# A change to a kernel

A Trainium2 kernel in raw Bass. Each change is traced through the code before it is run; then its result is given, and at the end why.

## The inputs

From the reference program:

~~~python
kernel_name = 'mk_cond_seq_d4_seqx_r8_e497c7'
~~~

The reference program's inputs, by name, type and shape:

~~~text
x: float32 [4, 256, 128]
cond_1024: float32 [4, 128]
mask_BxSxSx11_ik0: int32 [4, 256, 256, 11]
L0_cond_W_mod: float32 [128, 768]
L0_cond_b_mod: float32 [768]
L0_cond_W_qkv: float32 [128, 3072]
L0_cond_W_out: float32 [1024, 128]
L0_cond_b_out: float32 [128]
L0_cond_W1: float32 [128, 512]
L0_cond_b1: float32 [512]
L0_cond_W2: float32 [512, 128]
L0_cond_b2: float32 [128]
L1_cond_W_self: float32 [128, 256]
L1_cond_b_self: float32 [128]
L1_cond_w_bias: float32 [11]
L1_cond_b_bias: float32 []
L1_cond_Wq: float32 [2, 128, 128]
L1_cond_bq: float32 [2, 128]
L1_cond_Wk: float32 [2, 128, 128]
L1_cond_bk: float32 [2, 128]
L1_cond_Wout: float32 [2, 16, 8, 128]
L1_cond_bout: float32 [2, 128]
L2_cond_ln_g: float32 [128]
L2_cond_ln_b: float32 [128]
L2_cond_Wg: float32 [128, 128]
L2_cond_bg: float32 [128]
L2_cond_Wb: float32 [128, 128]
L2_cond_bb: float32 [128]
L2_cond_Wqkv: float32 [384, 128]
L2_cond_bqkv: float32 [384]
L2_cond_Wp: float32 [128, 128]
L2_cond_bp: float32 [128]
L2_cond_W1: float32 [512, 128]
L2_cond_b1: float32 [512]
L2_cond_W2: float32 [128, 512]
L2_cond_b2: float32 [128]
L3_cond_Wqkv: float32 [128, 384]
L3_cond_Wproj: float32 [128, 128]
L3_cond_bproj: float32 [128]
L3_cond_W1: float32 [128, 512]
L3_cond_b1: float32 [512]
L3_cond_W2: float32 [512, 128]
L3_cond_b2: float32 [128]
L3_cond_g1: float32 [128]
L3_cond_be1: float32 [128]
L3_cond_g2: float32 [128]
L3_cond_be2: float32 [128]
L3_cond_Wada: float32 [128, 768]
L3_cond_bada: float32 [768]
~~~

## The kernel

This version passes the check below. Parts that the changes do not touch are left out, as marked.

~~~python
import math
from contextlib import ExitStack
import concourse.bass as bass
from concourse import mybir
ALU = mybir.AluOpType
ACT = mybir.ActivationFunctionType
AX_X = mybir.AxisListType.X
F32 = mybir.dt.float32
BF16 = mybir.dt.bfloat16
I32 = mybir.dt.int32
B, T, D = 4, 256, 128
ROOMS = 2
H_ROOMS = 3
NT = T // 128
H = 16
DH0 = 64
DH = D // H
# ... lines 18 to 29 left out
def columns(widths):
    at, out = 0, {}
    for name, n in widths.items():
        out[name] = (at, at + n)
        at += n
    return out, at
W0_AT, W0_N = columns(W0_COLS)
W1_AT, W1_N = columns(W1_COLS)
W2_AT, W2_N = columns(W2_COLS)
W3_AT, W3_N = columns(W3_COLS)
VEC_AT, VEC_N = columns(VEC_COLS)
(SC0A, SH0A, G0A, GB0A, SC0B, SH0B, G0B, GB0B, SC2, SH2, G2, GB2,
 SC3A, SH3A, G3A, GB3A, SC3B, SH3B, G3B, GB3B) = range(20)
MODS = 20
GH = 4
GROUPS = H // GH
ST_LAG = GH + 2
PV_LAG = ST_LAG + 2
O_LAG = PV_LAG + 1
STEPS = H + O_LAG + 1
PT_RING = 3
STACK_ROWS = 9 * DH
W_PARTS = 4
SHIFT_ROW = 96
PT_LATE_RING = PT_RING + 4
SUM_RING = 4
PV_GROUP = {0: 2, 2: 4, 3: 4}
EXP_LN_SET = "natural_log_exp_and_others"
# ... lines 58 to 64 stand in the diff
L1_MASK, L1_MAX, L1_EXP, L1_SUM = 1, 2, 3, 4
L1_WEIGHTS, L1_TURN, L1_COPY = [4, 5, 8, 10], [5, 7, 10, 12], [6, 8, 11, 13]
L1_Y, L1_ADD = [9, 14], [10, 15]
L1_TICKS = L1_ADD[-1] + 1
ATTENTIONS = [(layer, b) for layer in (0, 2, 3) for b in range(B)]
HEAVY = [phase for layer, b in ATTENTIONS for phase in ([("gv", b)] if layer == 0 else []) + [("attention", layer, b)]]
FEEDS = {"0b": ("mlp", 0), "2a": ("qkv", 2), "3a": ("qkv", 3), "3b": ("mlp", 3)}
NEEDS = {"0b": ("project", 0), "2a": ("layer1",), "2b": ("project", 2), "3a": ("norm", "2b"), "3b": ("project", 3)}
def urgency(phase):
    name, *args = phase
    if name == "norm" and args[0] == "0a":
        return 0 if args[1] < ROOMS else 4
    if name in ("project", "norm") and args[0] != "3b":
        return {"project": 1, "2b": 2, "2a": 3, "3a": 3, "0b": 5}[name if name == "project" else args[0]]
    return {"edges": 6, "late mods": 7, "layer1": 5, "norm": 8, "qkv": 9, "mlp": 9}[name]
LIGHT = sorted([("late mods",)] + [(name, b) for name in ("edges", "layer1") for b in range(B)]
               + [("norm", name, b) for name in ("0a", "0b", "2a", "2b", "3a", "3b") for b in range(B)]
               + [("project", *a) for a in ATTENTIONS] + [("qkv", layer, b) for layer in (2, 3) for b in range(B)]
# ... lines 83 to 89 stand in the diff
STACK_TICKS = 12
EXTRA_EVERY = 4
U_BASE = {a: H * n for n, a in enumerate(ATTENTIONS)}
G_BASE = {a: GROUPS * n for n, a in enumerate(ATTENTIONS)}
O_BASE = {a: sum(H // HEADS_PER_O[x[0]] for x in ATTENTIONS[:n]) for n, a in enumerate(ATTENTIONS)}
FIRST_LATE = B * H
FIRST_LATE_G = B * GROUPS
def pt_slot(u):
    return u % PT_RING if u < FIRST_LATE else (u - FIRST_LATE + PT_RING) % PT_LATE_RING
def pt_before(u):
    return next((v for v in range(u - 1, -1, -1) if pt_slot(v) == pt_slot(u)), None)
SIDE = [("edges", b) for b in range(B)] + [("layer1", b) for b in range(B)]
def mT_step_of(layer, group):
    return GH * (group + 1) - (layer == 0)
SCORE_TICKS = 2 * H - 1
EDGE_TICKS = 24
def schedule():
    order, ticks, ended = [], {}, {}
    step = 0
    def tick(phase):
        order[-1][phase in LIGHT].append(phase)
        ticks[phase] = ticks.get(phase, 0) + 1
        if ticks[phase] == TICKS[phase[0]]:
            ended[phase] = step
    def can_start(phase):
        name, *args = phase
        if name == "gv":
            return ("norm", "0a", *args) in ended
# ... lines 118 to 157 left out
    while len(ended) < len(HEAVY) + len(LIGHT):
        order.append(([], []))
        last = None
        for phase in HEAVY:
            if phase not in ended and (phase in ticks or (can_start(phase) and (
                    last is None or last[0] == "gv" or ticks.get(last, 0) > SCORE_TICKS))):
                tick(phase)
            last = phase
# ... lines 166 to 236 left out
def o_at(layer, i):
    v, n = i - O_LAG, HEADS_PER_O[layer]
    return v // n if 0 <= v < H and v % n == n - 1 else None
def work_plan():
# ... lines 241 to 272 left out
    def qkv(layer, b):
        plan.append(("qk", layer, b))
# ... lines 275 to 284 left out
def cond_seq_kernel(nc, x_t, adj, w0, wqk0, w1, w2, w3, wp2, wproj3, vecs, rows, out_t):
    with ExitStack() as ctx:
        def sb(name, shape, dt=F32):
            return ctx.enter_context(nc.sbuf_tensor(name, shape, dt))
        def sem(name):
            return ctx.enter_context(nc.semaphore(name))
# ... lines 291 to 329 left out
        rest = room3[:, :, 3 * T:5 * T].rearrange("p r (s t) -> p r s t", s=2)
        oT = sb("oT", [128, ROOMS, 8, T])
        vpad = sb("vpad", [128, H_ROOMS, NT, H, 32])
        adj_s = sb("adj_s", [128, ROOMS, 2, NT, NG * NL], I32)
        hL = sb("hL", [128, T])
        stats = sb("stats", [128, NT, 6])
        mv = sb("mv", [128, NT, 2])
        lnv = sb("lnv", [128, NT])
        rstd = sb("rstd", [128, NT])
        xn = sb("xn", [128, NT, 128])
        room5 = sb("room5", [128, FC * T])
        ff = room5[:, :].rearrange("p (c t) -> p c t", c=FC)
        vbd = room5[:, 0:2 * D].rearrange("p (d c n) -> p d c n", d=2, c=4)
        wT = sb("wT", [128, 2, 4 * D])
        q1T = sb("q1T", [128, 2, T])
        kbd = sb("kbd", [128, 2, H * NG])
        sfT = sb("sfT", [128, T])
        sfb = sb("sfb", [128, T])
        sfrep = sb("sfrep", [128, 4, 32])
        nz = sb("nz", [1, T])
        cond1 = sb("cond1", [128, 2, NT * NG])
        vb1 = sb("vb1", [128, 2, NT * NG])
        room4 = sb("room4", [128, L1_UNITS * H * NG])
        aff = room4[:, :].rearrange("p (i h m) -> p i h m", i=L1_UNITS, h=H)
        adj_w = room4[:, 0:2 * NT * NG * NL].rearrange("p (d i l) -> p d i l", d=2, l=NL)
        negm = sb("negm", [128, 2, NT + 1, GH])
        m2 = sb("m2", [128, 2, NT, 128], BF16)
        mT = sb("mT", [128, 2, T], BF16)
# ... lines 358 to 364 stand in the diff
        wgt = sb("wgt", [128, 2, H, 32])
        psum = ctx.enter_context(nc.psum_tensor("psum", [128, 8, 512], F32))
        S_BANK, ST_BANK, O_BANK, W_BANK = 0, 2, 4, 6
        scratch = nc.dram_tensor("scratch", [ROOMS, 2, PARTS, DH, H * T], BF16).ap()
        vec_in = sem("vec_in")
        mod_in = sem("mod_in")
        wqk_in = sem("wqk_in")
        weights_in = sem("weights_in")
        w0_in = sem("w0_in")
        wbias_in = sem("wbias_in")
        x_loaded = [sem(f"x_loaded{b}") for b in range(B)]
        pads_zero = sem("pads_zero")
        consts = sem("consts")
        consts_step = sem("consts_step")
        more_step = sem("more_step")
        more_consts = sem("more_consts")
        act_exp_c = sem("act_exp_c")
        silu_ready = sem("silu_ready")
        setup_step = sem("setup_step")
        mods_full = sem("mods_full")
        mods_ready = sem("mods_ready")
        w_full = sem("w_full")
        w_by_act = sem("w_by_act")
        w_by_dve = sem("w_by_dve")
        def col(at, name, i=0, n=1):
            return vec[:, VEC_AT[name][0] + i:VEC_AT[name][0] + i + n]
        pads_in = sem("pads_in")
        late_step = sem("late_step")
# ... lines 393 to 431 left out
        lnsum_ready = sem("lnsum_ready")
        rden_ready = sem("rden_ready")
        o_done = sem("o_done")
# ... lines 435 to 453 left out
        def bank(key):
            return psum[:, W_BANK + W_BANK_OF[key], :]
# ... lines 456 to 463 left out
        def s_bank(*key):
            return psum[:, S_BANK + S_BANK_OF[key], :]
# ... lines 466 to 479 left out
        with nc.Block() as block:
            @block.sync
            def _(sp):
# ... lines 483 to 507 left out
                for src, dst in ((wp2, wpad[2]), (wproj3, wpad[3])):
                    by_j = src.rearrange("(g j d) n -> j d g n", g=4, j=4)
                    for j in range(4):
                        sp.dma_start(dst[32 * j:32 * j + DH, :, :], by_j[j]).then_inc(pads_in, 16)
                for a, (_, layer, b) in enumerate(QKVS):
# ... lines 513 to 521 left out
                    for half in range(2):
# ... lines 523 to 527 left out
                        for p in range(PARTS):
                            sp.wait_ge(part_in_dram[p], 16 * 2 * (a + 1))
                            copies = scratch[r, 0, p, :, at:at + H * T // 2].unsqueeze(0).broadcast_to([PARTS, DH, H * T // 2])
# ... lines 531 to 543 left out
            def _(pool):
# ... lines 545 to 556 left out
                def attention(layer, b):
                    for i in range(STEPS):
                        yield
                        if 0 <= i - ST_LAG < H and layer == 0:
# ... lines 561 to 564 left out
                            nc.gpsimd.tensor_tensor(pairsum[:, u % SUM_RING, :], pt[:, pt_slot(u), 0:T],
                                                    pt[:, pt_slot(u), T:2 * T], ALU.add
# ... lines 567 to 598 left out
                def layer1(b):
# ... lines 600 to 602 left out
                    for tick in range(L1_TICKS):
# ... lines 604 to 620 left out
                        if tick in L1_WEIGHTS:
# ... lines 622 to 625 left out
                            nc.gpsimd.tensor_tensor(wgt[:, w % 2, :, 0:NG], aff[:, w],
                                                    arec[:, w, :].unsqueeze(2).broadcast_to([128, H, NG]),
                                                    ALU.mult).then_inc(wgt_ready, 1)
# ... lines 629 to 669 left out
                step(nc.gpsimd.affine_select(out=mask1[:], in_=mask1[:], compare_op=ALU.is_ge, fill=0.0, base=0,
                                             pattern=[[-DH, H], [0, NG]], channel_multiplier=1))
                step(nc.gpsimd.affine_select(out=mask1[:], in_=mask1[:], compare_op=ALU.is_ge, fill=0.0, base=DH - 1,
                                             pattern=[[DH, H], [0, NG]], channel_multiplier=-1))
                by_head = mask2[:, :].rearrange("p (h g) -> p h g", g=DH)
                step(nc.gpsimd.memset(mask2[:], 1.0))
                step(nc.gpsimd.affine_select(out=by_head, in_=by_head, compare_op=ALU.is_ge, fill=0.0, base=0,
                                             pattern=[[-32, 4], [0, DH]], channel_multiplier=1))
                step(nc.gpsimd.affine_select(out=by_head, in_=by_head, compare_op=ALU.is_ge, fill=0.0, base=31,
                                             pattern=[[32, 4], [0, DH]], channel_multiplier=-1))
# ... lines 680 to 687 left out
            def _(act):
# ... lines 689 to 691 left out
                nc.scalar.activation(silu[:, 0, :], col(0, "cond", 0, B), ACT.Exp, scale=-1.0).then_inc(act_exp_c, 1)
                def norm(name, b):
# ... lines 694 to 697 left out
                    nc.scalar.activation(lnv[:], mv[:, :, 1], ACT.Ln, bias=eps[:, 0:1]
                                         ).then_inc(lnv_ready, 1)
                    act.wait_ge(lnv_ready, n + 1)
                    nc.scalar.activation(rstd[:], lnv[:], ACT.Exp, scale=-0.5).then_inc(rstd_ready, 1)
                    if name == "2b":
                        return
                    for tick in range(FM_TICK - 1):
                        if (name, b, tick) == ("0a", 0, 1):
                            for part in range(0, W_PARTS, 2):
                                act.wait_ge(w_full, part + 1)
                                nc.scalar.copy(w_heads(part), s_bank("W", part).rearrange("p (h s d) -> p s h d", s=2, d=DH0)
                                               ).then_inc(w_by_act, 1)
                        yield
                    fm, sc = ("fm", name, b), {"0a": SC0A, "0b": SC0B, "2a": SC2, "3a": SC3A, "3b": SC3B}[name]
                    wait_full(act, fm)
                    if name == "0a":
                        act.wait_ge(mods_ready, 1)
                    if name == "0a" and b >= H_ROOMS:
                        act.wait_ge(v_full, 2 * NT * (b - H_ROOMS + 1))
                    nc.scalar.activation(hT0[:, b % H_ROOMS] if name == "0a" else hL[:], bank(fm)[:, 0:T], ACT.Identity,
                                         scale=mod(sc, b), bias=mod(sc + 1, b)).then_inc(h_ready, 1)
                    read_by[fm] = (h_ready, h_after(name, b))
                def gv(b):
                    for n in range(H // 2):
                        yield
                        act.wait_ge(g_ready, H // 2 * b + n + 1)
                        nc.scalar.copy(qk0b[:, b % ROOMS, n], qk0[:, b % ROOMS, n]).then_inc(gb_ready, 1)
                    for t in range(NT):
                        if b >= ROOMS:
                            act.wait_ge(pt_used, U_BASE[0, b - ROOMS] + H)
                        act.wait_ge(v_full, 2 * (NT * b + t) + 1)
                        nc.scalar.copy(v0[:, b % ROOMS, t, 0:512], s_bank("V by act", t, b)).then_inc(v_by_act, 1)
# ... lines 730 to 736 stand in the diff
                        if g is not None:
                            at = G_BASE[layer, b] + g
                            act.wait_ge(mT_full, at + 1)
                            rows = s_bank("mT", at)[:, 0:T // 2].bitcast(BF16)
                            if layer == 0:
                                nc.scalar.copy(mT[:, at % 2, :], rows).then_inc(mT_ready, 1)
                            else:
                                if at - 2 >= FIRST_LATE_G:
                                    act.wait_ge(mT_spread, at - 2 - FIRST_LATE_G + 1)
                                nc.scalar.copy(mT[SHIFT_ROW:128, at % 2, :], rows[SHIFT_ROW:128]).then_inc(mT_ready, 1)
                        if 0 <= i - ST_LAG < H:
                            u = U_BASE[layer, b] + i - ST_LAG
                            act.wait_ge(st_full, u + 1)
                            if pt_before(u) is not None:
# ... lines 751 to 757 stand in the diff
                            o += O_BASE[layer, b]
                            if layer == 0:
                                act.wait_ge(pt_used, U_BASE[layer, b] + i - O_LAG + 1)
                                if o >= 2:
                                    act.wait_ge(o_done, o - 1)
                                sums = psum[:, O_BANK + o % 2, T:2 * T]
# ... lines 764 to 772 stand in the diff
                    yield
                    nc.scalar.preload_act_table_set(GELU_SET)
                    for c in range(FC):
                        key = ("ff", layer, c // 2, b)
                        wait_full(act, key)
                        done = FC * MLPS.index(("mlp", layer, b)) + c + 1
                        nc.scalar.activation(ff[:, c, :], bank(key)[:, (c % 2) * T:(c % 2 + 1) * T], ACT.Gelu,
                                             bias=col(0, "b1_0" if layer == 0 else "b1_3", c)
                                             ).then_inc(ff_ready, 1)
                        read_by[key] = (ff_ready, done)
                    nc.scalar.preload_act_table_set(EXP_LN_SET)
                def layer1(b):
                    first = L1_UNITS * b
                    for _ in range(3):
                        yield
                    wait_full(act, ("sf", b))
                    nc.scalar.activation(sfT[:], bank(("sf", b))[:, 0:T], ACT.Identity, bias=col(0, "b_self")
                                         ).then_inc(sf_ready, 1)
                    read_by["sf", b] = (sf_ready, b + 1)
                    yield
                    yield
                    wait_full(act, ("q1", b))
                    for d in range(2):
                        nc.scalar.activation(q1T[:, d], bank(("q1", b))[:, d * T:(d + 1) * T], ACT.Identity,
                                             bias=bq1s[:, d:d + 1], scale=float(DH) ** -0.5
                                             ).then_inc(q1_ready, 1)
                    read_by["q1", b] = (q1_ready, 2 * (b + 1))
                    for _ in range(L1_START - 5):
                        yield
                    for tick in range(L1_TICKS):
                        w = tick - L1_EXP
                        if 0 <= w < L1_UNITS:
                            act.wait_ge(aff_shifted, first + w + 1)
                            nc.scalar.activation(aff[:, w], aff[:, w], ACT.Exp).then_inc(aff_exp, 1)
# ... lines 807 to 815 left out
                def qkv(layer, b):
# ... lines 817 to 823 left out
                    key = ("qk", layer, b)
                    wait_full(act, key)
                    for s, name in enumerate("qk"):
# ... lines 827 to 835 left out
            def _(dve):
# ... lines 837 to 842 left out
                def silu_of_cond():
# ... lines 844 to 847 left out
                    nc.vector.tensor_tensor(silu[:, 0, :], silu[:, 2, :], col(0, "cond", 0, B), ALU.mult).then_inc(silu_ready, 1)
                def first_mods():
                    dve.wait_ge(mods_full, 1)
                    setup(nc.vector.tensor_tensor(raw[:, 0:6, :], psum[:, 2, 0:6 * B].rearrange("p (c b) -> p c b", b=B),
                                                  col(0, "mods", 0, 6).unsqueeze(2).broadcast_to([128, 6, B]), ALU.add))
                    for base, sc, sh, gate, bias in ((SC0A, 1, 0, 2, "b_out0"), (SC0B, 4, 3, 5, "b2_0")):
# ... lines 854 to 856 left out
                        setup(nc.vector.tensor_scalar(mods_all[:, base + 3, :], raw[:, gate, :], col(0, bias), None, ALU.mult))
                    nc.vector.tensor_scalar(bq1s[:], col(0, "bq1", 0, 2), float(DH) ** -0.5, None, ALU.mult)
                    nc.vector.tensor_tensor(bout1[:], col(0, "bout1", 0), col(0, "bout1", 1), ALU.add).then_inc(mods_ready, 1)
                def gated(key, b, gate, x_updates):
                    wait_full(dve, key)
                    dve.wait_ge(xb_ready, xb_at[b])
                    nc.vector.scalar_tensor_tensor(out=xT[:, b], in0=bank(key)[:, 0:T], scalar=mod(gate, b),
                                                   in1=xb[:, b], op0=ALU.mult, op1=ALU.add
                                                   ).then_inc(x_ready, 1)
                    read_by[key] = (x_ready, x_updates)
                def norm(name, b):
# ... lines 868 to 884 left out
                    for t in range(NT):
                        nc.vector.tensor_scalar(xn[:, t, :], bank(tok)[:, t * 128:(t + 1) * 128],
                                                mv[:, t, 0:1], rstd[:, t:t + 1], ALU.subtract, ALU.mult
# ... lines 888 to 898 left out
                    if name == "2b":
                        dve.wait_ge(xb_ready, xb_at[b])
                        nc.vector.scalar_tensor_tensor(out=xT[:, b], in0=bank(fm)[:, 0:T], scalar=mod(sc, b),
                                                       in1=xb[:, b], op0=ALU.mult, op1=ALU.add
# ... lines 903 to 924 left out
                def attention(layer, b):
                    for i in range(STEPS):
                        for h in score_heads(layer, i):
# ... lines 928 to 930 left out
                            bk = s_bank("s", u)
                            dve.wait_ge(s_full, u + 1)
                            if layer == 3:
                                ins = nc.vector.tensor_reduce(negm[:, g, :, j], bk[:, 0:384].rearrange(
                                    "p (n k) -> p n k", n=NT + 1), AX_X, ALU.max, negate=True)
                            else:
                                ins = nc.vector.tensor_reduce(negm[:, g, 0:NT, j], bk.rearrange("p (q k) -> p q k", q=NT),
                                                              AX_X, ALU.max, negate=True)
                            ins.then_inc(max_done, 1)
                            if j == GH - 1:
                                dve.wait_ge(max_done, u + 1)
                                if at >= 2:
                                    dve.wait_ge(mT_full, at - 1)
                                if at == 0:
                                    dve.wait_ge(more_consts, 1)
                                if layer == 3:
                                    late = at - G_BASE[3, 0] + 1
                                    nc.vector.tensor_tensor(negm[:, g, 1], negm[:, g, 1], negm[:, g, 2], ALU.min
                                                            ).then_inc(max_joined, 1)
                                    dve.wait_ge(max_joined, late)
                                if layer == 0:
                                    halves = m2[:, g].rearrange("p q (r c) -> p q r c", r=2)
                                    hi, lo = halves[:, :, :, 0:GH], halves[:, :, :, GH:2 * GH]
                                    neg = negm[:, g, 0:NT].unsqueeze(2).broadcast_to([128, NT, 2, GH])
                                else:
                                    hi = m2[:, g, :, SHIFT_ROW:SHIFT_ROW + GH]
                                    lo = m2[:, g, :, SHIFT_ROW + GH:SHIFT_ROW + 2 * GH]
                                    neg = negm[:, g, 0:NT]
                                nc.vector.tensor_copy(hi, neg).then_inc(negm_hi, 1)
                                dve.wait_ge(negm_hi, at + 1)
                                nc.vector.tensor_tensor(lo, neg, hi, ALU.subtract).then_inc(m2_ready, 1)
                        o = o_at(layer, i)
# ... lines 963 to 969 stand in the diff
                        if o is not None:
# ... lines 971 to 978 stand in the diff
                        yield
                    gated(("proj", layer, b), b, {0: G0A, 2: G2, 3: G3A}[layer], x_after("project", layer, b))
                def mlp(layer, b):
                    for _ in range(Y_TICK + 1):
                        yield
                    gated(("y", layer, b), b, {0: G0B, 3: G3B}[layer], x_after("mlp", layer, b))
                def late_mods():
                    yield
                    done = [0]
                    def step(ins):
                        done[0] += 1
                        ins.then_inc(late_step, 1)
                        dve.wait_ge(late_step, done[0])
                    wait_full(dve, ("mods",))
                    step(nc.vector.tensor_tensor(raw[:, 6:14, :], bank(("mods",))[:, 0:8 * B].rearrange(
                        "p (c b) -> p c b", b=B), col(0, "mods", 6, 8).unsqueeze(2).broadcast_to([128, 8, B]), ALU.add))
                    read_by["mods",] = (late_step, 1)
                    def mod4(i):
                        return mods_all[:, i, :]
                    for base, sc, sh, gate, bias in ((SC3A, 7, 6, 8, "bproj"), (SC3B, 10, 9, 11, "b2_3")):
                        nc.vector.tensor_scalar(mod4(base), raw[:, sc, :], 1.0, None, ALU.add)
                        nc.vector.tensor_copy(mod4(base + 1), raw[:, sh, :])
                        nc.vector.tensor_copy(mod4(base + 2), raw[:, gate, :])
                        step(nc.vector.tensor_scalar(mod4(base + 3), raw[:, gate, :], col(0, bias), None, ALU.mult))
                    for sc, gain, be in ((SC3A, "g1", "be1"), (SC3B, "g2", "be2")):
                        step(nc.vector.scalar_tensor_tensor(out=mod4(sc + 1), in0=mod4(sc), scalar=col(0, be),
                                                            in1=mod4(sc + 1), op0=ALU.mult, op1=ALU.add))
                        step(nc.vector.tensor_scalar(mod4(sc), mod4(sc), col(0, gain), None, ALU.mult))
                    nc.vector.tensor_scalar(mod4(SC2), raw[:, 12, :], col(0, "ln_g"), None, ALU.mult)
                    nc.vector.scalar_tensor_tensor(out=mod4(SH2), in0=raw[:, 12, :], scalar=col(0, "ln_b"),
                                                   in1=raw[:, 13, :], op0=ALU.mult, op1=ALU.add)
                    step(nc.vector.memset(mod4(G2), 1.0))
                    step(nc.vector.tensor_scalar(mod4(GB2), mod4(G2), col(0, "bp"), None, ALU.mult))
# ... lines 1012 to 1014 left out
                def edges(b):
# ... lines 1016 to 1021 left out
                    for d in range(2):
                        yield
                        nc.vector.tensor_tensor(adj_w[:, d], adj_m[d], wb, ALU.mult).then_inc(adjw_ready, 1)
# ... lines 1025 to 1035 left out
                    nc.vector.tensor_scalar(cond1[:], keep1[:, b], 1.0, -NEG, ALU.subtract, ALU.mult
# ... lines 1037 to 1042 left out
                def layer1(b):
# ... lines 1044 to 1062 left out
                    for d in range(2):
                        src = bank(("kv1", b))[:, d * NG:(d + 1) * NG].unsqueeze(1)
                        nc.vector.scalar_tensor_tensor(out=kbd[:, d].rearrange("p (h m) -> p h m", h=H),
                                                       in0=src.broadcast_to([128, H, NG]), scalar=col(0, "bk1", d),
                                                       in1=mask1[:], op0=ALU.add, op1=ALU.mult
                                                       ).then_inc(kbd_ready, 1)
                    for d in range(2):
                        src = bank(("kv1", b))[:, T + d * D:T + (d + 1) * D]
                        nc.vector.tensor_tensor(vbd[:, d], src.rearrange("p (c n) -> p c n", c=4),
                                                mask2[:].unsqueeze(1).broadcast_to([128, 4, 32]), ALU.mult
# ... lines 1073 to 1075 left out
                    for tick in range(L1_TICKS):
# ... lines 1077 to 1086 left out
                        if 0 <= i < L1_UNITS:
# ... lines 1088 to 1090 left out
                            nc.vector.tensor_tensor(aff[:, i], bank(("s1", i, b))[:, 0:H * NG].rearrange(
                                "p (h m) -> p h m", h=H), keep, ALU.mult).then_inc(aff_masked, 1)
# ... lines 1093 to 1108 left out
                def qkv(layer, b):
                    a = QKVS.index(("qkv", layer, b))
                    qk, v = ("qk", layer, b), ("v", layer, b)
# ... lines 1112 to 1116 left out
                    for s, name in enumerate("qk"):
                        nc.vector.scalar_tensor_tensor(out=rest[:, b % ROOMS, s], in0=bank(qk)[:, s * T:(s + 1) * T],
# ... lines 1119 to 1121 left out
                    read_by[qk] = (rest_ready, 2 * (a + 1))
# ... lines 1123 to 1128 left out
                    for t in range(NT):
                        src = bank(v)[:, t * D:(t + 1) * D].rearrange("p (h d) -> p h d", h=H)
                        if layer == 2:
                            ins = nc.vector.tensor_tensor(vpad[:, vroom, t, :, 0:DH], src,
                                                          bv2[:, :].rearrange("p (h d) -> p h d", h=H), ALU.add)
                        else:
                            ins = nc.vector.tensor_copy(vpad[:, vroom, t, :, 0:DH], src)
# ... lines 1136 to 1141 left out
            def _(pe):
# ... lines 1143 to 1145 left out
                def first_mods():
# ... lines 1147 to 1149 left out
                    for c in range(6):
                        at = W0_AT["mod"][0] + D * c
                        ins = nc.tensor.matmul(psum[:, 2, B * c:B * c + B], w0s[:, at:at + D], silu[:, 0, :],
# ... lines 1153 to 1177 left out
                        yield
                    key = ("fm", name, b)
                    wait_free(pe, key)
                    pe.wait_ge(xn_ready, NT * (n + 1))
                    for t in range(NT):
                        ins = nc.tensor.transpose(bank(key)[:, t * 128:(t + 1) * 128], xn[:, t, :], ident[:])
                    done(ins, key)
                    yield
                def gv(b):
                    if b == 0:
                        turn_weights(W_PARTS - 1)
                    pe.wait_ge(h_ready, h_after("0a", b))
                    for n in range(H // 2):
                        if b == 0 and n % 2 == 0:
                            pe.wait_ge((w_by_act, w_by_dve)[n // 2 % 2], n // 4 + 1)
                        wait_s_bank_free(pe, "G", n, b)
                        for s in range(2):
                            ins = nc.tensor.matmul(s_bank("G", n, b)[:, s * T:(s + 1) * T],
                                                   wqk0t[:, s, 128 * n:128 * (n + 1)], hT0[:, b % H_ROOMS],
                                                   start=True, stop=True)
                        ins.then_inc(g_full, 1)
                        yield
                    pe.wait_ge(w0_in, 16)
                    for t in range(NT):
                        for n, key in enumerate((("V by act", t, b), ("V by dve", t, b))):
                            wait_s_bank_free(pe, *key)
                            at = W0_AT["v"][0] + 512 * n
                            nc.tensor.matmul(s_bank(*key), hT0[:, b % H_ROOMS, t * 128:(t + 1) * 128],
# ... lines 1206 to 1212 stand in the diff
                    g_base, u_base, o_base = G_BASE[layer, b], U_BASE[layer, b], O_BASE[layer, b]
                    def scores(h):
                        u = u_base + h
                        bk = s_bank("s", u)
                        wait_s_bank_free(pe, "s", u)
                        keys, qs = stacks[0:STACK_ROWS, b % ROOMS, 1, h], stacks[0:STACK_ROWS, b % ROOMS, 0, h]
                        for q in range(NT):
                            lhs = qs[:, q * 128:(q + 1) * 128]
                            if layer != 3:
                                ins = nc.tensor.matmul(bk[:, q * T:(q + 1) * T], lhs, keys, start=True, stop=True)
                            else:
                                at = q * 128
                                nc.tensor.matmul(bk[:, at:at + (q + 1) * 128], lhs, keys[:, 0:(q + 1) * 128],
                                                 start=True, stop=False)
                                ins = nc.tensor.matmul(bk[:, at + q * 128:at + (q + 1) * 128], identb[:], mask_qk[:],
                                                       start=False, stop=True)
                        ins.then_inc(s_full, 1)
                    def score_pair(pair):
                        pe.wait_ge(gb_ready, H // 2 * b + pair[0] // 2 + 1)
                        for h in pair:
                            wait_s_bank_free(pe, "s", u_base + h)
                        for q in range(NT):
                            for h in pair:
                                half = slice(DH0 * (h % 2), DH0 * (h % 2 + 1))
                                ins = nc.tensor.matmul(s_bank("s", u_base + h)[:, q * T:(q + 1) * T],
                                                       qk0b[half, b % ROOMS, h // 2, 0, q * 128:(q + 1) * 128],
                                                       qk0b[half, b % ROOMS, h // 2, 1, :], start=True, stop=True)
                                if q == NT - 1:
# ... lines 1241 to 1249 left out
                    def scores_t(h):
                        u = u_base + h
                        g, j = g_base + h // GH, h % GH
                        bk = psum[:, ST_BANK + u % 2, :]
# ... lines 1254 to 1256 left out
                        for k in range(NT):
                            lhs, rhs = stacks[:, b % ROOMS, 1, h, k * 128:(k + 1) * 128], stacks[:, b % ROOMS, 0, h]
                            q0 = k * 128 if layer == 3 else 0
                            at = k * T
                            dst = bk[:, at:at + T - q0]
                            ins = nc.tensor.matmul(dst, lhs, rhs[:, q0:T], start=True, stop=(layer == 2))
                            if layer == 3:
                                ins = nc.tensor.matmul(bk[:, at:at + 128], identb[:], mask_kq[:], start=False, stop=True)
                        ins.then_inc(st_full, 1)
                    def turned_pair(pair):
                        u = u_base + pair[0]
                        g = g_base + pair[0] // GH
                        if u >= 2:
                            pe.wait_ge(pt_ready, u)
                        pe.wait_ge(g_ready, H // 2 * b + pair[0] // 2 + 1)
                        if pair[0] % GH == 0:
                            pe.wait_ge(mT_ready, g + 1)
                        if u == 0:
                            pe.wait_ge(more_consts, 1)
                            pe.wait_ge(mods_ready, 1)
                        for k in range(NT):
                            for h in pair:
                                half = slice(DH0 * (h % 2), DH0 * (h % 2 + 1))
                                nc.tensor.matmul(psum[:, ST_BANK + h % 2, k * T:(k + 1) * T],
                                                 qk0[half, b % ROOMS, h // 2, 1, k * 128:(k + 1) * 128],
                                                 qk0[half, b % ROOMS, h // 2, 0, :], start=True, stop=False)
                            for h in pair:
                                half = slice(DH0 * (h % 2), DH0 * (h % 2 + 1))
                                ins = nc.tensor.matmul(psum[:, ST_BANK + h % 2, k * T:(k + 1) * T],
                                                       sel[half, h % GH, :], mT[half, g % 2, :], start=False, stop=True)
# ... lines 1287 to 1293 stand in the diff
                            pe.wait_ge(v_by_dve, NT * (b + 1))
                        if heads[0] == 0 and layer != 0:
                            pe.wait_ge(vpad_ready, NT * (a + 1))
                        o = o_base + heads[0] // hpo
                        bk = psum[:, O_BANK + o % 2, :]
                        if heads[0] % hpo == 0 and o >= 2:
                            pe.wait_ge(o_done, o - 1)
# ... lines 1301 to 1310 stand in the diff
                                    ins.then_inc(pt_used, 1)
                        if layer != 0:
# ... lines 1313 to 1319 stand in the diff
                                             ).then_inc(pt_used, 1)
                    if layer != 0:
                        pe.wait_ge(stack_ready[a % ROOMS][0], 16 * 2 * PARTS * (a // ROOMS + 1))
                        pe.wait_ge(stack_sel, GROUPS * min(a + 1, ROOMS))
                    for i in range(STEPS):
                        if i == H // 2 and layer != 0:
                            pe.wait_ge(stack_ready[a % ROOMS][1], 16 * 2 * PARTS * (a // ROOMS + 1))
                        heads = score_heads(layer, i)
                        if len(heads) == 2:
                            score_pair(heads)
                        elif heads:
                            scores(i)
                        g = mT_step(layer, i)
                        if g is not None and layer == 0:
                            shift_rows(g)
                        yield
                        if g is not None and layer != 0:
                            shift_rows(g)
                        heads = turned_heads(layer, i)
                        if len(heads) == 2:
                            turned_pair(heads)
                        elif heads:
                            scores_t(i - ST_LAG)
                        n = PV_GROUP[layer]
                        if 0 <= i - PV_LAG < H and (i - PV_LAG) % n == n - 1:
                            values(range(i - PV_LAG - n + 1, i - PV_LAG + 1))
                        yield
                def late_mods():
                    cond = col(0, "cond", 0, B)
                    pe.wait_ge(weights_in, 16 * 4)
                    chunks = [(w3s, W3_AT["ada"][0] + D * c, silu[:, 0, :]) for c in range(6)]
                    chunks += [(w2s, W2_AT["gamma"][0], cond), (w2s, W2_AT["beta"][0], cond)]
                    key = ("mods",)
                    wait_free(pe, key)
                    for n, (w, at, c) in enumerate(chunks):
                        ins = nc.tensor.matmul(bank(key)[:, B * n:B * n + B], w[:, at:at + D], c, start=True, stop=True)
                    done(ins, key)
                    key = ("qw",)
                    wait_free(pe, key)
                    for b in range(B):
                        ins = nc.tensor.matmul(bank(key)[0:1, D * b:D * b + D], cond[:, b:b + 1],
                                               w1s[:, W1_AT["self_q"][0]:W1_AT["self_q"][1]], start=True, stop=True)
# ... lines 1362 to 1368 stand in the diff
                        pe.wait_ge(pads_in, 16 * 8)
# ... lines 1370 to 1376 stand in the diff
                        if last == chunks:
                            done(ins, key)
                        yield
                def mlp(layer, b):
                    ws, at = (w0s, W0_AT) if layer == 0 else (w3s, W3_AT)
                    pe.wait_ge(h_ready, h_after("0b" if layer == 0 else "3b", b))
                    for n in range(2):
                        key = ("ff", layer, n, b)
                        wait_free(pe, key)
                        for c in range(2):
                            w = at["w1"][0] + (2 * n + c) * 128
                            ins = nc.tensor.matmul(bank(key)[:, c * T:(c + 1) * T], ws[:, w:w + 128], hL[:],
                                                   start=True, stop=True)
                        done(ins, key)
                    for _ in range(Y_TICK):
                        yield
                    key = ("y", layer, b)
                    wait_free(pe, key)
                    for c in range(FC):
                        pe.wait_ge(ff_ready, FC * MLPS.index(("mlp", layer, b)) + c + 1)
                        ins = nc.tensor.matmul(bank(key)[:, 0:T], ws[:, at["w2"][0] + c * 128:at["w2"][0] + (c + 1) * 128],
                                               ff[:, c, :], start=(c == 0), stop=(c == FC - 1))
                    done(ins, key)
                    yield
                def layer1(b):
                    first = L1_UNITS * b
                    def w1(name, d=0):
                        at = W1_AT[name][0] + d * D
                        return w1s[:, at:at + D]
# ... lines 1406 to 1474 left out
                def qkv(layer, b):
                    ws, at = (w2s, W2_AT) if layer == 2 else (w3s, W3_AT)
                    pe.wait_ge(h_ready, h_after(f"{layer}a", b))
                    key = ("qk", layer, b)
                    wait_free(pe, key)
                    for s, name in enumerate("qk"):
# ... lines 1481 to 1541 left out
~~~

## The check

Each version is built for the chip and then run in the instruction-level simulator with its race detector on. The run must end, and the outputs must be finite and agree with the reference within bounds. A version can fail by a data race, a semaphore race, a deadlock, NaN or inf, wrong values, a read of memory that it has not written, or a refusal by the build. The simulator fills memory that was never written with NaN and refuses most reads of bytes that still belong to an earlier tile.

## Change 1, to the kernel above

~~~diff
--- before.py
+++ after.py
@@ -58,7 +58,8 @@
 GELU_SET = "gelu_and_others"
 PARTS = 3
 COPIES = PARTS * DH
-HEADS_PER_O = {0: 2, 2: 4, 3: 4}
+HEADS_PER_O = {0: 2, 2: 8, 3: 8}
+HEADS_PER_CHUNK = {0: 2, 2: 4, 3: 4}
 EXP_SCALE = {0: float(DH0) ** -0.5, 2: 1.0, 3: float(DH) ** -0.5}
 L1_UNITS = 2 * NT
 L1_START = 8
@@ -83,7 +84,7 @@
                + [("mlp", layer, b) for layer in (0, 3) for b in range(B)], key=urgency)
 FM_TICK = 6
 Y_TICK = 2
-PROJECT_CHUNKS = {0: [(0, 3), (3, 6), (6, 8)], 2: [(0, 2), (2, 3), (3, 4)], 3: [(0, 2), (2, 3), (3, 4)]}
+PROJECT_CHUNKS = {0: [(0, 3), (3, 6), (6, 8)], 2: [(0, 1), (1, 2), (2, 4)], 3: [(0, 1), (1, 2), (2, 4)]}
 PROJECT_EARLY = 2
 TICKS = {"late mods": 2, "norm": FM_TICK + 2, "edges": 8, "gv": H // 2 + 2 * NT + 1, "attention": 2 * STEPS, "project": len(PROJECT_CHUNKS[0]) + 1,
          "mlp": Y_TICK + 2, "layer1": L1_START + L1_TICKS, "qkv": 5}
@@ -358,7 +359,7 @@
         pt = sb("pt", [128, PT_LATE_RING, NT * T])
         wqk0t = pt[:, PT_RING:, :].rearrange("p r n -> p (r n)").rearrange("p (s n) -> p s n", s=2)
         pairsum = sb("pairsum", [128, SUM_RING, T])
-        rden = sb("rden", [128, 2, T])
+        rden = sb("rden", [128, 2, 2 * T])
         amax = sb("amax", [128, L1_UNITS, H])
         asum = sb("asum", [128, L1_UNITS, H])
         arec = sb("arec", [128, L1_UNITS, H])
@@ -730,7 +731,7 @@
                         yield
                         yield
                 def attention(layer, b):
-                    width = NT * T if layer != 3 else T + 128
+                    pt_width = NT * T if layer != 3 else T + 128
                     for i in range(STEPS):
                         yield
                         g = mT_step(layer, i)
@@ -751,7 +752,7 @@
                                 act.wait_ge(pt_used, pt_before(u) + 1)
                             elif layer != 0:
                                 act.wait_ge(g_full, H // 2 * B)
-                            nc.scalar.activation(pt[:, pt_slot(u), 0:width], psum[:, ST_BANK + u % 2, 0:width],
+                            nc.scalar.activation(pt[:, pt_slot(u), 0:pt_width], psum[:, ST_BANK + u % 2, 0:pt_width],
                                                  ACT.Exp, scale=EXP_SCALE[layer]).then_inc(pt_ready, 1)
                         o = o_at(layer, i)
                         if o is not None:
@@ -764,9 +765,10 @@
                             else:
                                 act.wait_ge(sums_ready, o - O_BASE[2, 0] + 1)
                                 sums = rden[:, o % 2, :]
-                            nc.scalar.activation(rden[:, o % 2, :], sums, ACT.Ln).then_inc(lnsum_ready, 1)
+                            width = T if layer == 0 else 2 * T
+                            nc.scalar.activation(rden[:, o % 2, 0:width], sums, ACT.Ln).then_inc(lnsum_ready, 1)
                             act.wait_ge(lnsum_ready, o + 1)
-                            nc.scalar.activation(rden[:, o % 2, :], rden[:, o % 2, :], ACT.Exp, scale=-1.0,
+                            nc.scalar.activation(rden[:, o % 2, 0:width], rden[:, o % 2, 0:width], ACT.Exp, scale=-1.0,
                                                  bias=(lnd if layer == 2 else zero)[:, 0:1]).then_inc(rden_ready, 1)
                         yield
                 def mlp(layer, b):
@@ -963,7 +965,7 @@
                         if o is not None and layer != 0:
                             o += O_BASE[layer, b]
                             dve.wait_ge(pt_used, U_BASE[layer, b] + i - O_LAG + 1)
-                            nc.vector.stream_shuffle(rden[:, o % 2, :], psum[:, O_BANK + o % 2, 0:T], [DH] * 32
+                            nc.vector.stream_shuffle(rden[:, o % 2, :], psum[:, O_BANK + o % 2, :], [DH] * 32
                                                      ).then_inc(sums_ready, 1)
                         yield
                         o = o_at(layer, i - 1)
@@ -971,8 +973,10 @@
                             c = o
                             o += O_BASE[layer, b]
                             dve.wait_ge(rden_ready, o + 1)
-                            nc.vector.tensor_tensor(oT[:, b % ROOMS, c, :], psum[:, O_BANK + o % 2, 0:T],
-                                                    rden[:, o % 2, :], ALU.mult).then_inc(o_done, 1)
+                            n = HEADS_PER_O[layer] // HEADS_PER_CHUNK[layer]
+                            nc.vector.tensor_tensor(oT[:, b % ROOMS, n * c:n * (c + 1), :].rearrange("p c t -> p (c t)"),
+                                                    psum[:, O_BANK + o % 2, 0:n * T], rden[:, o % 2, 0:n * T], ALU.mult
+                                                    ).then_inc(o_done, 1)
                         yield
                 def project(layer, b):
                     for _ in PROJECT_CHUNKS[layer]:
@@ -1206,7 +1210,7 @@
                                              w0s[:, at:at + 512], start=True, stop=True).then_inc(v_full, 1)
                             yield
                 def attention(layer, b):
-                    hpo = HEADS_PER_O[layer]
+                    hpo, hpc = HEADS_PER_O[layer], HEADS_PER_CHUNK[layer]
                     if layer != 0:
                         a = QKVS.index(("qkv", layer, b))
                         vroom = a % H_ROOMS
@@ -1287,7 +1291,7 @@
                                 if k == NT - 1:
                                     ins.then_inc(st_full, 1)
                     def values(heads):
-                        m = 128 // hpo
+                        m = 128 // hpc
                         q0 = 128 if layer == 3 else 0
                         if heads[0] == 0 and layer == 0:
                             pe.wait_ge(v_by_act, NT * (b + 1))
@@ -1301,10 +1305,11 @@
                         pe.wait_ge(pt_ready, u_base + heads[-1] + 1)
                         for k in range(NT):
                             for h in heads:
-                                at = m * (h % hpo)
+                                at = m * (h % hpc)
                                 lhs = v0[:, b % ROOMS, k, h * DH0:(h + 1) * DH0] if layer == 0 else vpad[:, vroom, k, h, :]
                                 qk = k * q0
-                                ins = nc.tensor.matmul(bk[at:at + m, qk:T], lhs,
+                                c0 = (h % hpo) // hpc * T
+                                ins = nc.tensor.matmul(bk[at:at + m, c0 + qk:c0 + T], lhs,
                                                  pt[:, pt_slot(u_base + h), k * T:(k + 1) * T - qk],
                                                  start=(k == 0), stop=(k == NT - 1))
                                 if k == NT - 1 and layer != 0:
@@ -1313,7 +1318,7 @@
                             return
                         pe.wait_ge(pairsum_ready, u_base + heads[-1] + 1)
                         for h in heads:
-                            at = m * (h % hpo)
+                            at = m * (h % hpc)
                             u = u_base + h
                             nc.tensor.matmul(bk[at:at + m, T:2 * T], ones[:, 0:m],
                                              pairsum[:, u % SUM_RING, :], start=True, stop=True
@@ -1362,7 +1367,7 @@
                     done(ins, key)
                     yield
                 def project(layer, b):
-                    chunks = H // HEADS_PER_O[layer]
+                    chunks = H // HEADS_PER_CHUNK[layer]
                     key = ("proj", layer, b)
                     wait_free(pe, key)
                     if layer != 0:
@@ -1370,7 +1375,7 @@
                     w = (w0s[:, W0_AT["out"][0]:W0_AT["out"][1]].rearrange("p (c n) -> p c n", c=8) if layer == 0
                          else wpad[layer])
                     for first, last in PROJECT_CHUNKS[layer]:
-                        pe.wait_ge(o_done, O_BASE[layer, b] + last)
+                        pe.wait_ge(o_done, O_BASE[layer, b] + (last * HEADS_PER_CHUNK[layer] - 1) // HEADS_PER_O[layer] + 1)
                         for c in range(first, last):
                             ins = nc.tensor.matmul(bank(key)[:, 0:T], w[:, c, :], oT[:, b % ROOMS, c, :],
                                                    start=(c == 0), stop=(c == chunks - 1))
~~~

### Trace

1. The hunks, in order.
 - Constants: `HEADS_PER_O` becomes 8 for layers 2 and 3; new `HEADS_PER_CHUNK` keeps 2/4/4. This moves `o_at` and `O_BASE`, and the counts of `o_done`, `sums_ready`, `lnsum_ready` and `rden_ready`.
 - `PROJECT_CHUNKS` for layers 2 and 3 becomes (0,1),(1,2),(2,4).
 - `rden` grows from [128, 2, 256] to [128, 2, 512].
 - ACT attention: `width` is renamed `pt_width` for the pt exp.
 - ACT Ln and Exp over `rden` use a new `width`, T or 2T.
 - DVE `stream_shuffle` reads the whole O bank.
 - DVE multiply writes n chunks of `oT`.
 - PE attention: `hpc`; `m = 128 // hpc`; column offset `c0`; row `at` from `h % hpc`, in the layer 0 sums too.
 - PE project: chunk count, and the `o_done` threshold.

2. Lags: GH=4, so ST_LAG=6, PV_LAG=8, O_LAG=9, STEPS=26. `o_at` for n=8 fires at v=7 and v=15, so i=16 and i=24, giving o=0,1. The shifted call `o_at(layer, i - 1)` fires at i=17 and 25; 25 is the last trip, so nothing is lost. `O_BASE`: layer 0 has 8 per attention (0, 8, 16, 24), then (2,0)=32, (2,1)=34, and so on up to (3,3)=46. Every engine takes its count from this table.

3. PE values. `PV_GROUP` stays 4, so calls come at i=11, 15, 19, 23 with heads 0-3, 4-7, 8-11, 12-15. m=128//4=32. Head 0: at=0, c0=0; head 3: at=96, c0=0; head 4: at=0, c0=256; head 7: at=96, c0=256; head 8: o=base+1, at=0, c0=0; head 15: at=96, c0=256. The furthest column is 512, exactly one bank. For layer 3, k=1: qk=128, output c0+128:c0+256 is 128 wide and pt 256:384 is 128 wide, so shapes agree. `pt_width` there is 384, so those bytes are written.

4. Does `start=(k == 0)` of heads 4-7 damage heads 0-3 in the same bank? The Trainium skill's PSUM page says the first matmul clears the written bits of the bank in its quadrants, not the data. The group of heads 0-3 has run both k trips in an earlier call, so no further accumulation is due there. Inside one call the four heads open together, but each owns its own 32-partition quadrant, and the page makes groups in different quadrants independent. Head 4 at k=1 accumulates on columns its own k=0 marked. No partial sum is lost.

5. Can PE write columns 256:512 while DVE reads columns 0:256 of the same bank? The first DVE read is the shuffle at i=16, after `pt_used >= U_BASE + 16 - 9 + 1`, that is 8 heads complete; heads 4-7 are included. The multiply comes later on DVE. The next PE writer of that bank is o+2, held by `pe.wait_ge(o_done, o - 1)`, checked when `heads[0] % hpo == 0`, so at heads 0 and 8. For o=32 this is o_done≥31, so o=30 of layer 0 in bank 0 has finished; for o=33, ≥32. Heads 4 and 12 need no wait, since their bank was claimed by the preceding call. No bank conflict appears.

6. The shuffle: source [128, 512] fp32 in PSUM, destination [128, 512] in SBUF, mask `[DH] * 32` picks row 8 in each quadrant. Row 8 of a head's 32-row block was the sum row when `HEADS_PER_O` was 4, and m is still 32. Columns 0:256 carry sums of heads 0-3 and 256:512 those of heads 4-7, all written before the wait of step 5. The same applies to the products, so numerator and denominator stay paired.

7. ACT: `sums_ready >= o - 32 + 1` matches one shuffle per o. Layer 2 and 3 `sums` is `rden[:, o % 2, :]`, 512 wide, and `width` is 512; layer 0 reads psum T:2T, 256 wide, with `width` 256. The new `width` is assigned before its use, and the changed pt exp uses `pt_width`. The in-place Exp waits `lnsum_ready >= o + 1`; each o increments it once.

8. Is `rden[o % 2]` overwritten early? Its previous reader is the multiply of o-2. The shuffle waits on `pt_used`, which PE raises after `o_done >= o - 1`; o-2 is complete. At o=32 the previous reader is o=30, covered by ≥31.

9. DVE multiply: n=2, c=0 writes chunks 0:2, c=1 writes 2:4. `oT` is [128, 2, 8, 256], so chunks 0:2 are contiguous and merge to 512. Chunk 2c + (h%8)//4 = h//4, the order `wpad` had. For layer 0, n=1 and c runs 0 to 7. Only one tensor operand is in PSUM, within the limit the skill's PSUM page gives.

10. Project thresholds. Layer 2: last=1 gives (4-1)//8+1=1; last=2 gives 7//8+1=1; last=4 gives 15//8+1=2. Chunks 0 and 1 come from o=0, chunks 2 and 3 from o=1: all are covered. Layer 0: last=3 gives 5//2+1=3; 6 gives 6; 8 gives 8, as before. `chunks` is 4 for layers 2 and 3, so `stop` falls on c=3 and `last == chunks` fires. Three spans remain, so `TICKS` is unchanged.

11. Could the coarser count deadlock? Old project spans needed 8, 12 and 16 heads; the new ones need 8, 8 and 16. DVE and ACT wait points are now i=16 and 24, a subset of 12, 16, 20, 24. PE's claims wait only on the previous attention, where heads 8 formerly waited on this attention's chunk 0. Pt slots are freed per head, at the same calls. The schedule lines that start a project are left out; tick counts feeding them do not move. No new cycle is visible.

12. Reuse of `oT` room b%2 by attention b+2: the multiply now lands at i=17 instead of 13 for chunk 0, and at 25 instead of 21 for chunk 2. Chunks 1 and 3 keep their step. Writes are no earlier, and they hang behind PE values that follow the earlier project on PE's queue, where the skill's TensorE page says matmuls complete in program order. The queue placement itself rests on unprinted scheduling.

13. Layer 0 in `values`: hpc=2, m=64, c0=(h%2)//2*T=0, sums at T:2T. Identical to before.

14. Space: `rden` grows by 2*256*4=2048 bytes per partition. Declarations are left out, so the total cannot be formed; a small residual risk of a refusal stays.

15. No fault was found. The riskiest new access is the full-bank shuffle together with PE's second half-bank write, closed by the `pt_used` wait for 8 heads and PE's `o_done` claim. The forecast is a pass, with unseen space and other uses of `HEADS_PER_O` as the remaining doubt.

Verdict before the run: it passes the check (chance of passing: 85 in 100).

### Result

The version passed the check. It also gave the right result on a Trainium2 chip.

## Why change 1 passed

A near version deadlocked:

~~~text
DeadlockException: Deadlock detected!
simulate(): machine quiescent with 14 timeline(s) still parked — deadlock:
  Core 0: DVE waits for PE, PE waits for DVE.
  Core 0: DVE is stuck at I-3705 (EventSemaphore, just before kernel.py:865): work_full0 (Sem125) is 55 and must be >= 56. PE I-6373 (Matmult, kernel.py:1380) would add 1, but comes 1 instruction after I-6372, where PE is stuck; 37 more instructions would add to it.
  Core 0: PE is stuck at I-6372 (Matmult, kernel.py:1380): o_done (Sem175) is 37 and must be >= 38. DVE I-3708 (TensorTensor, kernel.py:977) would add 1, but comes 2 instructions after I-3705, where DVE is stuck; 10 more instructions would add to it.
[cut]
~~~

From that version to this one:

~~~diff
--- before.py
+++ after.py
@@ -85,5 +85,5 @@
 FM_TICK = 6
 Y_TICK = 2
-PROJECT_CHUNKS = {0: [(0, 3), (3, 6), (6, 8)], 2: [(0, 2), (2, 4)], 3: [(0, 2), (2, 4)]}
+PROJECT_CHUNKS = {0: [(0, 3), (3, 6), (6, 8)], 2: [(0, 1), (1, 2), (2, 4)], 3: [(0, 1), (1, 2), (2, 4)]}
 PROJECT_EARLY = 2
 TICKS = {"late mods": 2, "norm": FM_TICK + 2, "edges": 8, "gv": H // 2 + 2 * NT + 1, "attention": 2 * STEPS, "project": len(PROJECT_CHUNKS[0]) + 1,
@@ -1376,5 +1376,5 @@
                          else wpad[layer])
                     for first, last in PROJECT_CHUNKS[layer]:
-                        pe.wait_ge(o_done, O_BASE[layer, b] + last * HEADS_PER_CHUNK[layer] // HEADS_PER_O[layer])
+                        pe.wait_ge(o_done, O_BASE[layer, b] + (last * HEADS_PER_CHUNK[layer] - 1) // HEADS_PER_O[layer] + 1)
                         for c in range(first, last):
                             ins = nc.tensor.matmul(bank(key)[:, 0:T], w[:, c, :], oT[:, b % ROOMS, c, :],
~~~

The easiest break is the queue order on DVE at the end of an attention. The last multiply, `o_at(layer, i - 1)` at trip 25, falls in the attention's last of 52 ticks. DVE's `project` yields once per entry of `PROJECT_CHUNKS[layer]`, and its `gated` wait follows. The line that keeps the order is `2: [(0, 1), (1, 2), (2, 4)]`, and the same for 3: three spans, as in the passing kernel, while the last multiply stays on trip 25.

The near version has two spans, `(0, 2), (2, 4)`. `TICKS` still grants 4 ticks, since it uses `len(PROJECT_CHUNKS[0])`, but DVE's `project` yields only twice, so the `gated` wait is emitted in its third tick instead of its fourth. Its message shows the effect. DVE stands before the projection result, `work_full0` 55 of 56. PE stands at I-6372 because `o_done` is 37 of 38. The multiply that would raise it, I-3708, is queued behind DVE's wait. The base of (2, 2) is 36 and every base of layers 2 and 3 is even, so 38 at a project matmul is the second multiply of that attention.

The rule comes from the code and the message: an in-order engine must not queue a wait for another engine ahead of the instruction which that engine needs. The exact start tick of `project` lies in left-out schedule lines.

The trace in hindsight. The forecast was right. Steps 10 and 11 came nearest to the deciding place. Step 10 has one false reason: "Three spans remain, so `TICKS` is unchanged". `TICKS` takes `len(PROJECT_CHUNKS[0]) + 1` = 4 whatever layers 2 and 3 hold; the span count instead sets the yields before `gated`. Step 11 found no cycle without comparing `gated` with the trip-25 multiply on DVE's queue, and it leaned on the left-out start rule. The thresholds 1, 1, 2 and the trips 16, 24 and 17, 25 recount correctly, as do the O bases 32 to 46. Step 12 rested on unprinted scheduling and step 14 on unprinted declarations; the run settles both for this build, and the chip gave the right result.

To carry over. When a change regroups work that generators emit tick by tick, count the yields ahead of each cross-engine wait. Check that the wait is still queued after the same engine's instruction that its partner needs.
